# A change to a kernel

A Trainium2 kernel in raw Bass. Each change is traced through the code before it is run; then its result is given, and at the end why.

## The inputs

From the reference program:

~~~python
kernel_name = 'mk_flamingo_gated_d1_seqx_r8_929d22'
~~~

The reference program's inputs, by name, type and shape:

~~~text
x: float32 [8, 128, 128]
ctx_1024: float32 [8, 128, 128]
g_xattn: float32 [1]
g_ffn: float32 [1]
L0_xattn_Wk: float32 [128, 128]
L0_xattn_Wv: float32 [128, 128]
L0_xattn_bv: float32 [128]
L0_xattn_Wq: float32 [128, 128]
L0_xattn_bq: float32 [128]
L0_xattn_Wo: float32 [128, 128]
L0_xattn_bo: float32 [128]
L0_ffn_router_w: float32 [128, 16]
L0_ffn_expert_bias: float32 [16]
L0_ffn_shared_w1: float32 [1, 128, 512]
L0_ffn_shared_w2: float32 [1, 128, 512]
L0_ffn_shared_w3: float32 [1, 512, 128]
L0_ffn_routed_w1: float32 [16, 128, 128]
L0_ffn_routed_w2: float32 [16, 128, 128]
L0_ffn_routed_w3: float32 [16, 128, 128]
~~~

## The kernel

This version passes the check below. Parts that the changes do not touch are left out, as marked.

~~~python
from contextlib import ExitStack
import concourse.bass as bass
from concourse import mybir
F32 = mybir.dt.float32
BF16 = mybir.dt.bfloat16
I32 = mybir.dt.int32
U32 = mybir.dt.uint32
ALU = mybir.AluOpType
ACT = mybir.ActivationFunctionType
AX = mybir.AxisListType.X
P = 128
def flamingo_block(
    nc: bass.Bass,
    x: bass.AP,
    ctx_in: bass.AP,
    attn_params: bass.AP,
    row_params: bass.AP,
    shared_w: bass.AP,
    routed_w: bass.AP,
    out: bass.AP,
):
    B, S, D = x.shape
    E = routed_w.shape[0]
    H = shared_w.shape[1] // 3
    HJ = H // P
    G = B // 2
    SCALE = float(D) ** -0.5
    EPS = 1e-5
    TOP = 2
    PLACES = 8
    DENSE = TOP
    SHARED = G * HJ
    FIRST = SHARED
    PLACED = FIRST + G
    SECOND = PLACED + PLACES // 2
    CHUNKS = SECOND + G
    assert S == P and D == P and B == 8 and E == 16
    UP_BANK = (7, 6, 1)
    SUM_BANK = (4, 3)
    Y_BANK = (5, 0, 2)
    with ExitStack() as stack:
        def sb(name, shape, dt=F32):
            return stack.enter_context(nc.sbuf_tensor(name, shape, dt))
        def sem(name):
            return stack.enter_context(nc.semaphore(name))
        bank = [stack.enter_context(nc.psum_tensor(f"bank{i}", [P, 512], F32)) for i in range(8)]
        x_sb = sb("x_sb", [P, B, D])
        ctx_sb = sb("ctx_sb", [P, B, D])
        params = sb("params", [P, 4 * D + 2 + E])
        wo_sb, wq_sb, wk_sb, wv_sb = (params[:, m * D:(m + 1) * D] for m in range(4))
        bq_col, bv_col = params[:, 4 * D:4 * D + 1], params[:, 4 * D + 1:4 * D + 2]
        rw_sb = params[:, 4 * D + 2:4 * D + 2 + E]
        rows = sb("rows", [P, D + E + 2])
        bo_rows, ebias, gains = rows[:, 0:D], rows[:, D:D + E], rows[:, D + E:D + E + 2]
        shared_sb = sb("shared_sb", [P, 3 * H])
        w1s, w2s = shared_sb[:, 0:H], shared_sb[:, H:2 * H]
        w3s = shared_sb[:, 2 * H:3 * H].rearrange("p (j d) -> p j d", j=HJ)
        tile_w = sb("tile_w", [P, DENSE + PLACES, 3 * P])
        ident = sb("ident", [P, P])
# ... lines 60 to 93 left out
        x2n = sb("x2n", [P, B, D])
        x2nT = sb("x2nT", [P, B + 1, S])
        th = sb("th", [P, B, E])
        sel = sb("sel", [P, B, E])
# ... lines 98 to 122 left out
        silu_t = sb("silu_t", [P, 3, 256])
        hid = sb("hid", [P, 3, 256])
        acc = sb("acc", [P, B + 1, D])
        final = sb("final", [P, B, D])
        rest_w = sb("rest_w", [P, 2, 3 * P])
        rest_silu = sb("rest_silu", [P, 512])
# ... lines 129 to 176 left out
        x2n_turned = sem("x2n_turned")
        x2nT_ready = sem("x2nT_ready")
        rw_ready = sem("rw_ready")
        logitsT_done = sem("logitsT_done")
        logitsT_ready = sem("logitsT_ready")
        logits_done = sem("logits_done")
        th_ready = sem("th_ready")
        route_step = sem("route_step")
        onehot_ready = sem("onehot_ready")
        counts_done = sem("counts_done")
        chosen_ready = sem("chosen_ready")
        gates_ready = sem("gates_ready")
        dense_hot_ready = sem("dense_hot_ready")
        dense_part_ready = sem("dense_part_ready")
        dense_expert_ready = sem("dense_expert_ready")
        places_ready = sem("places_ready")
        count_ready = sem("count_ready")
        up_done = sem("up_done")
        silu_ready = sem("silu_ready")
        hid_ready = sem("hid_ready")
        down_done = sem("down_done")
        acc_ready = sem("acc_ready")
        final_ready = sem("final_ready")
        rest_w_loaded = [sem(f"rest_w_loaded{i}") for i in range(2)]
        rest_up_done = sem("rest_up_done")
        rest_silu_ready = sem("rest_silu_ready")
        rest_hid_ready = sem("rest_hid_ready")
        rest_down_done = sem("rest_down_done")
        rest_added = sem("rest_added")
        block = stack.enter_context(nc.Block())
        x_dram = x.rearrange("b s d -> s b d")
        c_dram = ctx_in.rearrange("b s d -> s b d")
        o_dram = out.rearrange("b s d -> s b d")
        def twos(g):
            return slice(2 * g, 2 * g + 2)
        LOADS = (slice(0, 2), slice(2, 4), slice(4, 8))
        def load_of(g):
            return min(g, 2)
        def split(ap):
            return ap[:, 0:256].rearrange("p (b s) -> p b s", b=2)
        @block.sync
        def _(sp):
# ... lines 219 to 224 left out
            def load_expert(i, e):
                sp.dma_start(tile_w[:, i, :], routed_w[bass.ds(e, 1), :, :].rearrange("e p f -> (e p) f")).then_inc(w_loaded[i], 16)
# ... lines 227 to 238 left out
            for g in range(G):
                sp.wait_ge(final_ready, g + 1)
                sp.dma_start(o_dram[:, twos(g), :], final[:, twos(g), :]).then_inc(stored, 16)
            sp.wait_ge(count_ready, 1)
            pairs = sp.value_load(pair_count[0:1, 0:1], min_val=0, max_val=B * E)
            with sp.If(pairs > PLACES):
# ... lines 245 to 248 left out
                sp.wait_ge(rest_added, 2 * E)
                sp.dma_start(o_dram, final[:, :, :]).then_inc(stored, 16)
                sp.wait_ge(stored, 16 * (G + 1))
            with sp.Else():
                sp.wait_ge(stored, 16 * G)
        @block.gpsimd
        def _(pool):
# ... lines 256 to 262 left out
            pool.iota(expert_index[:, :], pattern=[[1, E]], base=0, channel_multiplier=0,
                      allow_small_or_imprecise_dtypes=True).then_inc(route_consts_ready, 1)
            pool.iota(expert_back[:, :], pattern=[[-1, E]], base=E - 1, channel_multiplier=0,
                      allow_small_or_imprecise_dtypes=True).then_inc(route_consts_ready, 1)
            pool.iota(pair_back[:, :, :], pattern=[[-1, B * E]], base=B * E, channel_multiplier=0,
                      allow_small_or_imprecise_dtypes=True).then_inc(route_consts_ready, 1)
            pool.memset(gates[:, B * E:B * E + 1], 0.0).then_inc(route_consts_ready, 1)
            pool.memset(x2nT[:, B, :], 0.0).then_inc(route_consts_ready, 1)
            pool.memset(rw_wide[:, :], 0.0).then_inc(rw_ready, 1)
            pool.memset(acc[:, B, :], 0.0).then_inc(route_consts_ready, 1)
            def inverse_deviation(g):
                pool.wait_ge(var_ready, g + 1)
                pool.tensor_tensor(rstd[:, 0, twos(g)], var_eps[:, 0, twos(g)], neg_half[:, :], ALU.pow).then_inc(rstd_ready, 1)
            def normalise(g):
                pool.wait_ge(rstd_ready, g + 1)
                for b in (2 * g, 2 * g + 1):
                    pool.tensor_scalar(xn[:, b, :], x_sb[:, b, :], mean_var[:, 0, b, 0:1], rstd[:, 0, b:b + 1],
                                       ALU.subtract, ALU.mult).then_inc(xn_ready[g], 1)
            def inverse_deviation2(g):
                pool.wait_ge(var2_ready, g + 1)
                pool.tensor_tensor(rstd[:, 1, twos(g)], var_eps[:, 1, twos(g)], neg_half[:, :], ALU.pow).then_inc(rstd2_ready, 1)
            def normalise2(g):
                pool.wait_ge(rstd2_ready, g + 1)
                for b in (2 * g, 2 * g + 1):
                    pool.tensor_scalar(x2n[:, b, :], x2[:, b, :], mean_var[:, 1, b, 0:1], rstd[:, 1, b:b + 1],
                                       ALU.subtract, ALU.mult).then_inc(x2n_ready[g], 1)
            def add_bias(g):
                pool.wait_ge(bias_ready, 1)
                pool.wait_ge(x_loaded[load_of(g)], 16)
                pool.tensor_tensor(xb[:, twos(g), :], x_sb[:, twos(g), :], bias_rows[:, None, :].to_broadcast([P, 2, D]), ALU.add)\
                    .then_inc(xb_ready[g], 1)
# ... lines 294 to 316 left out
            pool.wait_ge(th_ready, 1)
            pool.tensor_scalar(scored[:, :, :], th[:, :, :], half_gain[:, 0:1], half_gain[:, 0:1], ALU.mult, ALU.add)\
                .then_inc(chosen_ready, 1)
            pool.wait_ge(onehot_ready, TOP)
            pool.tensor_tensor(chosen[:, :, :], onehot[:, 0, :, :], onehot[:, 1, :, :], ALU.add).then_inc(chosen_ready, 1)
            pool.wait_ge(chosen_ready, 2)
            pool.wait_ge(route_consts_ready, 5)
            pool.tensor_tensor(gates[:, 0:B * E].rearrange("p (b e) -> p b e", b=B), chosen[:, :, :], scored[:, :, :], ALU.mult)\
                .then_inc(gates_ready, 1)
            pool.wait_ge(gates_ready, 1)
            pool.wait_ge(dense_hot_ready, 1)
            for i in range(DENSE):
                pool.tensor_tensor(dense_part[:, i, :, :], gates[:, 0:B * E].rearrange("p (b e) -> p b e", b=B),
                                   dense_hot[:, i:i + 1, :].to_broadcast([P, B, E]), ALU.mult).then_inc(dense_part_ready, 1)
        @block.scalar
        def _(act):
            act.dma_start(params[:, D:4 * D + 2 + E], attn_params[:, D:4 * D + 2 + E]).then_inc(params_loaded, 16)
            act.dma_start(wo_sb, attn_params[:, 0:D]).then_inc(wo_loaded, 16)
            act.dma_start(rows[:, :], row_params.to_broadcast([P, D + E + 2])).then_inc(rows_loaded, 16)
            nc.scalar.preload_act_table(ACT.Exp)
            def copy_ctx(g, src):
                act.wait_ge(ctx_turned, g + 1)
                nc.scalar.copy(ctxT[:, twos(g), :], split(src)).then_inc(ctxT_ready[g], 1)
            def copy_x(g, src):
                act.wait_ge(xn_turned, g + 1)
                nc.scalar.activation(xnT[:, twos(g), :], split(src), ACT.Identity, bias=1.0).then_inc(xnT_ready[g], 1)
            def copy_h(g, src):
                act.wait_ge(h_done, g + 1)
                nc.scalar.copy(h[:, twos(g), :], split(src)).then_inc(h_ready[g], 1)
            def copy_values(g, src):
                act.wait_ge(vo_done, g + 1)
                nc.scalar.copy(vo[:, twos(g), :], split(src)).then_inc(vo_ready[g], 1)
            def softmax(g, src):
                act.wait_ge(max_ready, g + 1)
                for i in range(2):
                    b = 2 * g + i
                    nc.scalar.activation(probs[:, b, :], src[:, i * S:(i + 1) * S], ACT.Exp, bias=neg_max[:, b:b + 1],
                                         accum_out=row_sum[:, b:b + 1]).then_inc(probs_ready, 1)
            def copy_probs(g, src):
                act.wait_ge(probs_turned, g + 1)
                nc.scalar.copy(probsT[:, twos(g), :], split(src)).then_inc(probsT_ready[g], 1)
            def copy_x2(g, src):
                act.wait_ge(x2n_turned, g + 1)
                nc.scalar.copy(x2nT[:, twos(g), :], split(src)).then_inc(x2nT_ready, 1)
            def copy_logits(src):
                act.wait_ge(logitsT_done, 1)
                nc.scalar.copy(logitsT[:, :], src[:, 0:256]).then_inc(logitsT_ready, 1)
            def squash(src):
                act.wait_ge(logits_done, 1)
                nc.scalar.activation(th[:, :, :].rearrange("p (g b) e -> p g b e", b=2),
                                     src[:, 0:256].rearrange("p (b g e) -> p g b e", b=2, g=G)[:, :, :, 0:E], ACT.Tanh, scale=0.5)\
                    .then_inc(th_ready, 1)
            def silu(k):
                act.wait_ge(up_done, k + 1)
                if k >= 3:
                    act.wait_ge(hid_ready, k - 2)
                nc.scalar.activation(silu_t[:, k % 3, :], bank[UP_BANK[k % 3]][:, 0:256], ACT.Silu).then_inc(silu_ready, 1)
            copy_ctx(0, bank[1])
            act.wait_ge(rows_loaded, 16)
            nc.scalar.activation(tanh_g[:, :], gains, ACT.Tanh).then_inc(tanh_ready, 1)
            act.wait_ge(tanh_ready, 1)
            act.wait_ge(wo_turned, 1)
            nc.scalar.mul(woT[:, :], bank[2][:, 0:D], tanh_g[:, 0:1]).then_inc(woT_ready, 1)
            copy_h(0, bank[0])
            copy_x(0, bank[1])
            act.wait_ge(vo_w_done, 1)
            nc.scalar.copy(vo_w[:, :], bank[3][:, 0:D]).then_inc(vo_w_ready, 1)
            copy_ctx(1, bank[6])
            softmax(0, bank[5])
            copy_ctx(2, bank[0])
            copy_probs(0, bank[3])
            copy_values(1, bank[2])
# ... lines 389 to 416 left out
            squash(bank[0])
            for k in range(9, CHUNKS):
                silu(k)
            act.wait_ge(count_ready, 1)
            pairs = act.value_load(pair_count[0:1, 0:1], min_val=0, max_val=B * E)
            with act.If(pairs > PLACES):
                for k in range(2 * E):
                    act.wait_ge(rest_up_done, k + 1)
                    if k >= 1:
                        act.wait_ge(rest_hid_ready, k)
                    nc.scalar.activation(rest_silu[:, :], bank[7][:, :], ACT.Silu).then_inc(rest_silu_ready, 1)
        @block.vector
        def _(dve):
            steps = [0]
            def step(ins):
                ins.then_inc(route_step, 1)
                steps[0] += 1
                dve.wait_ge(route_step, steps[0])
            stat_steps = [0]
            def moments(n, src, g, ready):
                for b in (2 * g, 2 * g + 1):
                    nc.vector.bn_stats(stats[:, n, b, :], src[:, b, :]).then_inc(stats_step, 1)
                for b in (2 * g, 2 * g + 1):
                    stat_steps[0] += 1
                    dve.wait_ge(stats_step, stat_steps[0])
                    nc.vector.bn_aggr(mean_var[:, n, b, :], stats[:, n, b, :]).then_inc(stats_step, 1)
                stat_steps[0] += 2
                dve.wait_ge(stats_step, stat_steps[0])
                nc.vector.tensor_scalar(var_eps[:, n, twos(g)], mean_var[:, n, twos(g), 1], EPS, None, ALU.add).then_inc(ready, 1)
            def moments_x(g):
                dve.wait_ge(x_loaded[load_of(g)], 16)
                moments(0, x_sb, g, var_ready)
            def normalise(g):
                dve.wait_ge(rstd_ready, g + 1)
                for b in (2 * g, 2 * g + 1):
                    nc.vector.tensor_scalar(xn[:, b, :], x_sb[:, b, :], mean_var[:, 0, b, 0:1], rstd[:, 0, b:b + 1],
                                            ALU.subtract, ALU.mult).then_inc(xn_ready[g], 1)
            def copy_x(g, src):
                dve.wait_ge(xn_turned, g + 1)
                nc.vector.tensor_scalar(xnT[:, twos(g), :], split(src), 1.0, None, ALU.add).then_inc(xnT_ready[g], 1)
            def copy_values(g, src):
                dve.wait_ge(vo_done, g + 1)
                nc.vector.tensor_copy(vo[:, twos(g), :], split(src)).then_inc(vo_ready[g], 1)
            def copy_h(g, src):
                dve.wait_ge(h_done, g + 1)
                nc.vector.tensor_copy(h[:, twos(g), :], split(src)).then_inc(h_ready[g], 1)
            def maximum(g, src):
                dve.wait_ge(scores_done, g + 1)
                nc.vector.tensor_reduce(neg_max[:, twos(g)], split(src), AX, ALU.max, negate=True).then_inc(max_ready, 1)
            def invert(g):
                dve.wait_ge(probs_ready, 2 * g + 2)
                nc.vector.reciprocal(inv_sum[:, twos(g)], row_sum[:, twos(g)]).then_inc(inv_ready, 1)
            def residual(g, src):
                dve.wait_ge(pv_done, g + 1)
                dve.wait_ge(inv_ready, g + 1)
                dve.wait_ge(xb_ready[g], 1)
                for i in range(2):
                    b = 2 * g + i
                    nc.vector.scalar_tensor_tensor(x2[:, b, :], src[:, i * D:(i + 1) * D], inv_sum[:, b:b + 1], xb[:, b, :],
                                                   ALU.mult, ALU.add).then_inc(x2_ready, 1)
            def moments_x2(g):
                dve.wait_ge(x2_ready, 2 * g + 2)
                moments(1, x2, g, var2_ready)
            def normalise2(g):
                dve.wait_ge(rstd2_ready, g + 1)
                for b in (2 * g, 2 * g + 1):
                    nc.vector.tensor_scalar(x2n[:, b, :], x2[:, b, :], mean_var[:, 1, b, 0:1], rstd[:, 1, b:b + 1],
                                            ALU.subtract, ALU.mult).then_inc(x2n_ready[g], 1)
            def weigh():
                dve.wait_ge(th_ready, 1)
                dve.wait_ge(route_consts_ready, 8)
                step(nc.vector.scalar_tensor_tensor(sel[:, :, :], th[:, :, :], 0.5, ebias_half[:, None, :].to_broadcast([P, B, E]),
                                                    ALU.mult, ALU.add))
                for b in range(B):
                    last = nc.vector.max(top_values[:, b, :], sel[:, b, :])
                step(last)
            def choose():
                for b in range(B):
                    last = nc.vector.max_index(top_index[:, b, :], top_values[:, b, :], sel[:, b, :])
                step(last)
            def mark():
                for k in range(TOP):
                    nc.vector.tensor_tensor(onehot[:, k, :, :], expert_index[:, None, :].to_broadcast([P, B, E]),
                                            top_index[:, :, k:k + 1].to_broadcast([P, B, E]), ALU.is_equal).then_inc(onehot_ready, 1)
            counts = bank[5][:, 0:B * E]
            def pick_dense():
                dve.wait_ge(counts_done, 1)
                step(nc.vector.reduce_sum(total[:, :], counts.rearrange("p (b e) -> p e b", b=B), AX))
                step(nc.vector.scalar_tensor_tensor(expert_key[:, :], total[:, :], float(E), expert_back[:, :], ALU.mult, ALU.add))
                step(nc.vector.max(dense_key[:, :], expert_key[:, :]))
                step(nc.vector.tensor_copy(dense_bits[:, :], dense_key[:, 0:DENSE]))
                nc.vector.tensor_scalar(dense_expert[:, :], dense_bits[:, :], E - 1, E - 1, ALU.bitwise_and, ALU.bitwise_xor)\
                    .then_inc(dense_expert_ready, 1)
                nc.vector.tensor_tensor(dense_hot[:, :, :], expert_key[:, None, :].to_broadcast([P, DENSE, E]),
                                        dense_key[:, 0:DENSE, None].to_broadcast([P, DENSE, E]), ALU.is_equal).then_inc(dense_hot_ready, 1)
            def pick_places():
                nc.vector.tensor_scalar(sparse[:, :], expert_key[:, :], dense_key[:, DENSE - 1:DENSE], None, ALU.is_lt)
                step(nc.vector.scalar_tensor_tensor(pair_used[:, :, :], counts.rearrange("p (b e) -> p b e", b=B), 0.0, pair_back[:, :, :],
                                                    ALU.is_gt, ALU.mult))
                step(nc.vector.tensor_tensor(pair_key[:, :, :], pair_used[:, :, :], sparse[:, None, :].to_broadcast([P, B, E]), ALU.mult))
                step(nc.vector.max(place_key[:, :], pair_key[:, :, :].rearrange("p b e -> p (b e)")))
                step(nc.vector.tensor_scalar(place_gate[:, :], place_key[:, :], -1.0, float(B * E), ALU.mult, ALU.add))
                nc.vector.tensor_scalar(place_expert[:, :], place_gate[:, :], E - 1, None, ALU.bitwise_and).then_inc(places_ready, 1)
                nc.vector.tensor_scalar(place_block[:, :], place_gate[:, :], E.bit_length() - 1, P.bit_length() - 1,
                                        ALU.logical_shift_right, ALU.logical_shift_left).then_inc(places_ready, 2)
            def count_pairs():
                step(nc.vector.tensor_scalar(pair_flag[:, :, :], pair_key[:, :, :], 0.0, None, ALU.is_gt))
                with nc.allow_low_precision(reason="whole numbers up to 128"):
                    nc.vector.reduce_sum(pair_count[:, :], pair_flag[:, :, :].rearrange("p b e -> p (b e)"), AX).then_inc(count_ready, 1)
            def gate_dense():
                dve.wait_ge(dense_part_ready, DENSE)
                step(nc.vector.reduce_sum(dense_gate[:, :], dense_part[:, :, :, :].rearrange("p i b e -> p (i b) e"), AX))
            def share(k):
                dve.wait_ge(silu_ready, k + 1)
                if k >= 3:
                    dve.wait_ge(down_done, k - 2)
                nc.vector.tensor_tensor(hid[:, k % 3, :], silu_t[:, k % 3, :], bank[UP_BANK[k % 3]][:, 256:512], ALU.mult)\
                    .then_inc(hid_ready, 1)
            acc_steps = [0]
            def sum_shared(t):
                dve.wait_ge(down_done, 2 * HJ * (t + 1))
                acc_steps[0] += 1
                nc.vector.scalar_tensor_tensor(acc[:, 4 * t:4 * t + 4, :].rearrange("p b d -> p (b d)"), bank[SUM_BANK[t]][:, :], tanh_g[:, 1:2],
                                               x2[:, 4 * t:4 * t + 4, :].rearrange("p b d -> p (b d)"), ALU.mult, ALU.add).then_inc(acc_ready, 1)
            def add_first(g):
                k = FIRST + g
                dve.wait_ge(down_done, k + 1)
                dve.wait_ge(acc_ready, acc_steps[0])
                for i in range(2):
                    b = 2 * g + i
                    nc.vector.scalar_tensor_tensor(acc[:, b, :], bank[Y_BANK[k % 3]][:, i * D:(i + 1) * D], dense_gate[:, b:b + 1], acc[:, b, :],
                                                   ALU.mult, ALU.add).then_inc(acc_ready, 1)
                acc_steps[0] += 2
            def add_second(g):
                k = SECOND + g
                dve.wait_ge(down_done, k + 1)
                dve.wait_ge(acc_ready, acc_steps[0])
                for i in range(2):
                    b = 2 * g + i
                    last = nc.vector.scalar_tensor_tensor(final[:, b, :], bank[Y_BANK[k % 3]][:, i * D:(i + 1) * D],
                                                          dense_gate[:, B + b:B + b + 1], acc[:, b, :], ALU.mult, ALU.add)
                last.then_inc(final_ready, 1)
            moments_x(0)
            dve.wait_ge(kq_done, 1)
            step(nc.vector.reduce_sum(kq_sum[:, :], bank[0][:, 0:D], AX))
            step(nc.vector.tensor_scalar(kq_shift[:, :], bank[0][:, D:D + 1], kq_sum[:, 0:1], SCALE / D, ALU.subtract, ALU.mult))
            nc.vector.tensor_scalar(kq[:, :], bank[0][:, 0:D], SCALE, kq_shift[:, 0:1], ALU.mult, ALU.add).then_inc(kq_ready, 1)
            normalise(0)
            dve.wait_ge(consts_ready, 2)
            nc.vector.tensor_scalar(bv_mat[:, :], ones_mat[:, :], bv_col, None, ALU.mult).then_inc(bv_ready, 1)
            moments_x(1)
            moments_x(2)
            maximum(0, bank[5])
            dve.wait_ge(bias_done, 1)
            dve.wait_ge(tanh_ready, 1)
            dve.wait_ge(rows_loaded, 16)
            nc.vector.scalar_tensor_tensor(bias_rows[:, :], bo_rows, tanh_g[:, 0:1], bank[4][:, 0:D], ALU.mult, ALU.add).then_inc(bias_ready, 1)
            moments_x(3)
            invert(0)
# ... lines 576 to 591 left out
            moments_x2(1)
            share(0)
            share(1)
            residual(2, bank[0])
            share(2)
            moments_x2(2)
            residual(3, bank[0])
            moments_x2(3)
            for k in range(3, 9):
                share(k)
            weigh()
            share(9)
            choose()
            mark()
            share(10)
            pick_dense()
            share(11)
            share(12)
            pick_places()
            count_pairs()
            share(13)
            gate_dense()
            sum_shared(0)
            share(14)
            share(15)
            share(FIRST)
            share(FIRST + 1)
            sum_shared(1)
            for g in range(G):
                add_first(g)
                share(FIRST + 2 + g)
            _, gate_at = nc.values_load_multi_w_load_instructions(
                place_gate[0:1, :], engines=[mybir.EngineType.DVE], min_val=0, max_val=B * E,
                skip_runtime_bounds_check_because="a place of 129")
            _, block_at = nc.values_load_multi_w_load_instructions(
                place_block[0:1, :], engines=[mybir.EngineType.DVE], min_val=0, max_val=B * P,
                skip_runtime_bounds_check_because="a block of nine")
            acc_flat = acc[:, :, :].rearrange("p b d -> p (b d)")
            def add_places(q):
                k = PLACED + q
                dve.wait_ge(down_done, k + 1)
                for i in range(2):
                    j = 2 * q + i
                    dve.wait_ge(acc_ready, acc_steps[0])
                    place = acc_flat[:, bass.ds(block_at[j], D)]
                    nc.vector.scalar_tensor_tensor(place, bank[Y_BANK[k % 3]][:, i * D:(i + 1) * D], gates[:, bass.ds(gate_at[j], 1)], place,
                                                   ALU.mult, ALU.add).then_inc(acc_ready, 1)
                    acc_steps[0] += 1
            for q in range(PLACES // 2):
                add_places(q)
                share(PLACED + 2 + q)
            for g in range(G):
                if g == 1:
                    share(SECOND + 3)
                add_second(g)
                if g == 0:
                    share(SECOND + 2)
            pairs = dve.value_load(pair_count[0:1, 0:1], min_val=0, max_val=B * E)
            with dve.If(pairs > PLACES):
                nc.vector.tensor_scalar(left[:, :, :], pair_key[:, :, :], place_key[:, 7:8], None, ALU.is_lt)
                step(nc.vector.tensor_tensor(left_gates[:, :, :], gates[:, 0:B * E].rearrange("p (b e) -> p b e", b=B),
                                             sparse[:, None, :].to_broadcast([P, B, E]), ALU.mult))
                step(nc.vector.tensor_tensor(left_gates[:, :, :], left_gates[:, :, :], left[:, :, :], ALU.mult))
                dve.wait_ge(stored, 16 * G)
                for k in range(2 * E):
                    e, t = k // 2, k % 2
                    dve.wait_ge(rest_silu_ready, k + 1)
                    if k >= 1:
                        dve.wait_ge(rest_down_done, k)
                    nc.vector.tensor_tensor(rest_hid[:, :], rest_silu[:, :], bank[6][:, :], ALU.mult).then_inc(rest_hid_ready, 1)
                    dve.wait_ge(rest_down_done, k + 1)
                    if k >= 2:
                        dve.wait_ge(rest_added, k - 1)
                    for b in range(4 * t, 4 * t + 4):
                        last = nc.vector.scalar_tensor_tensor(final[:, b, :], bank[5][:, (b % 4) * D:(b % 4 + 1) * D], left_gates[:, b, e:e + 1],
                                                              final[:, b, :], ALU.mult, ALU.add)
                    last.then_inc(rest_added, 1)
        @block.tensor
        def _(pe):
            def keep_busy(n, spare):
                ones = nc.const_aps.tensor(1.0, [P, 512], BF16)
                for _ in range(n):
                    nc.tensor.matmul(bank[spare][:, :], ones[:, 0:P], ones, start=True, stop=True)
            def turn_ctx(g, dst):
                pe.wait_ge(ctx_loaded[load_of(g)], 16)
                for i in range(2):
                    last = nc.tensor.transpose(dst[:, i * P:(i + 1) * P], ctx_sb[:, 2 * g + i, :], ident[:, :])
                last.then_inc(ctx_turned, 1)
            def turn_x(g, dst):
                pe.wait_ge(xn_ready[g], 2)
                for i in range(2):
                    last = nc.tensor.transpose(dst[:, i * P:(i + 1) * P], xn[:, 2 * g + i, :], ident[:, :])
                last.then_inc(xn_turned, 1)
            def keys(g, dst):
                pe.wait_ge(ctxT_ready[g], 1)
                nc.tensor.matmul(dst[:, 0:256], kq[:, :], ctxT[:, twos(g), :], start=True, stop=True).then_inc(h_done, 1)
            def values(g, dst):
                pe.wait_ge(ctxT_ready[g], 1)
                for i in range(2):
                    last = nc.tensor.matmul(dst[:, i * P:(i + 1) * P], ctxT[:, 2 * g + i, :], vo_w[:, :], start=True, stop=True)
                last.then_inc(vo_done, 1)
            def score(g, dst):
                pe.wait_ge(xnT_ready[g], 1)
                pe.wait_ge(h_ready[g], 1)
                for i in range(2):
                    last = nc.tensor.matmul(dst[:, i * P:(i + 1) * P], xnT[:, 2 * g + i, :], h[:, 2 * g + i, :], start=True, stop=True)
                last.then_inc(scores_done, 1)
            def turn_probs(g, dst):
                for i in range(2):
                    pe.wait_ge(probs_ready, 2 * g + i + 1)
                    last = nc.tensor.transpose(dst[:, i * P:(i + 1) * P], probs[:, 2 * g + i, :], ident[:, :])
                last.then_inc(probs_turned, 1)
            def attend(g, dst):
                pe.wait_ge(probsT_ready[g], 1)
                pe.wait_ge(vo_ready[g], 1)
                for i in range(2):
                    last = nc.tensor.matmul(dst[:, i * P:(i + 1) * P], probsT[:, 2 * g + i, :], vo[:, 2 * g + i, :], start=True, stop=True)
                last.then_inc(pv_done, 1)
            def turn_x2(g, dst):
                for i in range(2):
                    pe.wait_ge(x2n_ready[g], i + 1)
                    last = nc.tensor.transpose(dst[:, i * P:(i + 1) * P], x2n[:, 2 * g + i, :], ident[:, :])
                last.then_inc(x2n_turned, 1)
            def route(dst):
                pe.wait_ge(rw_ready, 2)
                pe.wait_ge(x2nT_ready, G)
                for g in range(G):
                    last = nc.tensor.matmul(dst[32 * g:32 * g + 32, 0:256], rw_wide[:, :], x2nT[:, twos(g), :], start=True, stop=True,
                                            tile_position=(0, 32 * g))
                last.then_inc(logitsT_done, 1)
            def turn_logits(dst):
                pe.wait_ge(logitsT_ready, 1)
                for i in range(2):
                    last = nc.tensor.transpose(dst[:, i * P:(i + 1) * P], logitsT[:, i * P:(i + 1) * P], ident[:, :])
                last.then_inc(logits_done, 1)
            def up(k, w1, w2, g):
                if k >= 3:
                    pe.wait_ge(hid_ready, k - 2)
                dst = bank[UP_BANK[k % 3]]
                nc.tensor.matmul(dst[:, 0:256], w1, x2nT[:, twos(g), :], start=True, stop=True)
                nc.tensor.matmul(dst[:, 256:512], w2, x2nT[:, twos(g), :], start=True, stop=True).then_inc(up_done, 1)
            def share_up(k):
                g, j = k // HJ, k % HJ
                pe.wait_ge(x2nT_ready, g + 1)
                up(k, w1s[:, j * P:(j + 1) * P], w2s[:, j * P:(j + 1) * P], g)
            def share_down(k):
                g, j = k // HJ, k % HJ
                pe.wait_ge(hid_ready, k + 1)
                dst = bank[SUM_BANK[g // 2]]
                for i in range(2):
                    c = 2 * (g % 2) + i
                    last = nc.tensor.matmul(dst[:, c * P:(c + 1) * P], hid[:, k % 3, i * P:(i + 1) * P], w3s[:, j, :],
                                            start=(j == 0 and c == 0), stop=(j == HJ - 1), skip_group_check=True)
                last.then_inc(down_done, 1)
            def dense_up(n, g):
                pe.wait_ge(w_loaded[n], 16)
                up((FIRST, SECOND)[n] + g, tile_w[:, n, 0:P], tile_w[:, n, P:2 * P], g)
            def dense_down(n, g):
                k = (FIRST, SECOND)[n] + g
                pe.wait_ge(hid_ready, k + 1)
                dst = bank[Y_BANK[k % 3]]
                for i in range(2):
                    last = nc.tensor.matmul(dst[:, i * D:(i + 1) * D], hid[:, k % 3, i * P:(i + 1) * P], tile_w[:, n, 2 * P:3 * P],
                                            start=True, stop=True)
                last.then_inc(down_done, 1)
            keep_busy(8, 4)
            pe.wait_ge(params_loaded, 16)
            nc.tensor.matmul(bank[0][:, 0:D], wk_sb, wq_sb, start=True, stop=True)
            nc.tensor.matmul(bank[0][:, D:D + 1], wk_sb, bq_col, start=True, stop=True).then_inc(kq_done, 1)
            pe.wait_ge(ident_ready, 1)
            turn_ctx(0, bank[1])
            pe.wait_ge(wo_loaded, 16)
            nc.tensor.transpose(bank[2][:, 0:D], wo_sb, ident[:, :]).then_inc(wo_turned, 1)
            pe.wait_ge(kq_ready, 1)
            keys(0, bank[0])
            turn_x(0, bank[1])
            pe.wait_ge(bv_ready, 1)
            pe.wait_ge(woT_ready, 1)
            nc.tensor.matmul(bank[4][:, 0:D], bv_mat[:, :], woT[:, :], start=True, stop=True).then_inc(bias_done, 1)
            nc.tensor.matmul(bank[3][:, 0:D], wv_sb, woT[:, :], start=True, stop=True).then_inc(vo_w_done, 1)
            turn_ctx(1, bank[6])
            score(0, bank[5])
            pe.wait_ge(vo_w_ready, 1)
# ... lines 775 to 838 left out
            for i in range(TOP):
                last = nc.tensor.matmul(bank[5][:, 0:B * E], ones_bf[:, :], onehot[:, i, :, :].rearrange("p b e -> p (b e)"),
                                        start=(i == 0), stop=(i == TOP - 1))
            last.then_inc(counts_done, 1)
            share_down(9)
            for k in range(12, SHARED):
                share_up(k)
                share_down(k - 2)
            dense_up(0, 0)
            share_down(SHARED - 2)
            dense_up(0, 1)
            share_down(SHARED - 1)
            dense_up(0, 2)
            pe.wait_ge(places_ready, 3)
            pe.wait_ge(count_ready, 1)
            dense_down(0, 0)
            dense_up(0, 3)
            dense_down(0, 1)
            _, block_at = nc.values_load_multi_w_load_instructions(
                place_block[0:1, :], engines=[mybir.EngineType.PE], min_val=0, max_val=B * P,
                skip_runtime_bounds_check_because="a block of nine")
            x2nT_flat = x2nT[:, :, :].rearrange("p b s -> p (b s)")
            def place_up(q):
                k = PLACED + q
                pe.wait_ge(hid_ready, k - 2)
                dst = bank[UP_BANK[k % 3]]
                for i in range(2):
                    j = 2 * q + i
                    pe.wait_ge(w_loaded[DENSE + j], 16)
                    xt = x2nT_flat[:, bass.ds(block_at[j], S)]
                    nc.tensor.matmul(dst[:, i * P:(i + 1) * P], tile_w[:, DENSE + j, 0:P], xt, start=True, stop=True)
                    last = nc.tensor.matmul(dst[:, (2 + i) * P:(3 + i) * P], tile_w[:, DENSE + j, P:2 * P], xt, start=True, stop=True)
                last.then_inc(up_done, 1)
            def place_down(q):
                k = PLACED + q
                pe.wait_ge(hid_ready, k + 1)
                pe.wait_ge(acc_ready, 2 + 2 * (G + q - 2))
                dst = bank[Y_BANK[k % 3]]
                for i in range(2):
                    last = nc.tensor.matmul(dst[:, i * D:(i + 1) * D], hid[:, k % 3, i * P:(i + 1) * P], tile_w[:, DENSE + 2 * q + i, 2 * P:3 * P],
                                            start=True, stop=True)
                last.then_inc(down_done, 1)
            place_up(0)
            dense_down(0, 2)
            place_up(1)
            pe.wait_ge(acc_ready, 2 + 2)
            dense_down(0, 3)
            for q in range(PLACES // 2):
                if q + 2 < PLACES // 2:
                    place_up(q + 2)
                else:
                    dense_up(1, q + 2 - PLACES // 2)
                place_down(q)
            for g in range(G):
                if g + 2 < G:
                    dense_up(1, g + 2)
                if g < 3:
                    pe.wait_ge(acc_ready, 2 + 2 * (G + PLACES // 2 + g - 2))
                else:
                    pe.wait_ge(final_ready, 1)
                dense_down(1, g)
            pairs = pe.value_load(pair_count[0:1, 0:1], min_val=0, max_val=B * E)
            with pe.If(pairs > PLACES):
                pe.wait_ge(final_ready, G)
                for k in range(2 * E):
                    e, t = k // 2, k % 2
                    w = rest_w[:, e % 2, :]
                    pe.wait_ge(rest_w_loaded[e % 2], 16 * (e // 2 + 1))
                    if k >= 1:
                        pe.wait_ge(rest_hid_ready, k)
                    xt = x2nT[:, 4 * t:4 * t + 4, :]
                    nc.tensor.matmul(bank[7][:, :], w[:, 0:P], xt, start=True, stop=True)
                    nc.tensor.matmul(bank[6][:, :], w[:, P:2 * P], xt, start=True, stop=True).then_inc(rest_up_done, 1)
                    pe.wait_ge(rest_hid_ready, k + 1)
                    if k >= 1:
                        pe.wait_ge(rest_added, k)
                    for i in range(4):
                        last = nc.tensor.matmul(bank[5][:, i * D:(i + 1) * D], rest_hid[:, i * P:(i + 1) * P], w[:, 2 * P:3 * P], start=True, stop=True)
                    last.then_inc(rest_down_done, 1)
_INS = ['x', 'ctx_1024']
def kernel(**inputs):
# ... lines 920 to 925 left out
    for name in _INS:
        a = _np.ascontiguousarray(inputs[name])
        arrays[f"in_{name}_dram"] = a
        args.append(nc.dram_tensor(f"in_{name}_dram", a.shape, _mybir.dt.from_np(a.dtype), kind="ExternalInput").ap())
# ... lines 930 to 941 left out
    for name, a in packed.items():
        arrays[f"in_{name}_dram"] = a
        args.append(nc.dram_tensor(f"in_{name}_dram", a.shape, _mybir.dt.from_np(a.dtype), kind="ExternalInput").ap())
    shape = inputs["x"].shape
    args.append(nc.dram_tensor("out_0_dram", shape, _mybir.dt.float32, kind="ExternalOutput").ap())
    flamingo_block(nc, *args)
    r = _run(nc, [arrays], core_ids=[0])
    return r.results[0]["out_0_dram"]
~~~

## The check

Each version is built for the chip and then run in the instruction-level simulator with its race detector on. The run must end, and the outputs must be finite and agree with the reference within bounds. A version can fail by a data race, a semaphore race, a deadlock, NaN or inf, wrong values, a read of memory that it has not written, or a refusal by the build. The simulator fills memory that was never written with NaN and refuses most reads of bytes that still belong to an earlier tile. The race detector takes semaphore waits and drains, with what follows from them, as order. Queue order serves between TensorE's matmuls and transposes, except in the row-tile case below; on another engine it does not order a compute instruction's write after an earlier compute instruction's read, whatever the distance. It also counts as data races, when nothing orders them, two engines on one PSUM bank and 32-partition quadrant, reads included; two matmuls from different row tiles of one tiling mode into one bank and quadrant; and two Pool instructions in which different Q7 cores both read or both write the same 16 partitions, the cores being counted from each operand's start partition. A wait on an engine's compute instruction covers its earlier compute instructions. Most reads of SBUF or PSUM bytes last written under another tensor's name are refused, padding included.

## Change 1, to the kernel above

~~~diff
--- before.py
+++ after.py
@@ -192,6 +192,7 @@
         places_ready = sem("places_ready")
         count_ready = sem("count_ready")
         up_done = sem("up_done")
+        gate_side_done = sem("gate_side_done")
         silu_ready = sem("silu_ready")
         hid_ready = sem("hid_ready")
         down_done = sem("down_done")
@@ -367,7 +368,10 @@
                                      src[:, 0:256].rearrange("p (b g e) -> p g b e", b=2, g=G)[:, :, :, 0:E], ACT.Tanh, scale=0.5)\
                     .then_inc(th_ready, 1)
             def silu(k):
-                act.wait_ge(up_done, k + 1)
+                if k < SECOND:
+                    act.wait_ge(up_done, k + 1)
+                else:
+                    act.wait_ge(gate_side_done, k - SECOND + 1)
                 if k >= 3:
                     act.wait_ge(hid_ready, k - 2)
                 nc.scalar.activation(silu_t[:, k % 3, :], bank[UP_BANK[k % 3]][:, 0:256], ACT.Silu).then_inc(silu_ready, 1)
@@ -528,8 +532,15 @@
                 step(nc.vector.reduce_sum(dense_gate[:, :], dense_part[:, :, :, :].rearrange("p i b e -> p (i b) e"), AX))
             def share(k):
                 dve.wait_ge(silu_ready, k + 1)
+                if k >= SECOND:
+                    dve.wait_ge(up_done, k + 1)
                 if k >= 3:
                     dve.wait_ge(down_done, k - 2)
+                if k == CHUNKS - 1:
+                    for i in range(2):
+                        nc.vector.tensor_tensor(hid[:, k % 3, i * P:(i + 1) * P], silu_t[:, k % 3, i * P:(i + 1) * P],
+                                                bank[UP_BANK[k % 3]][:, (2 + i) * P:(3 + i) * P], ALU.mult).then_inc(hid_ready, 1)
+                    return
                 nc.vector.tensor_tensor(hid[:, k % 3, :], silu_t[:, k % 3, :], bank[UP_BANK[k % 3]][:, 256:512], ALU.mult)\
                     .then_inc(hid_ready, 1)
             acc_steps = [0]
@@ -549,9 +560,12 @@
                 acc_steps[0] += 2
             def add_second(g):
                 k = SECOND + g
-                dve.wait_ge(down_done, k + 1)
                 dve.wait_ge(acc_ready, acc_steps[0])
                 for i in range(2):
+                    if g < G - 1:
+                        dve.wait_ge(down_done, k + 1)
+                    else:
+                        dve.wait_ge(down_done, k + 1 + i)
                     b = 2 * g + i
                     last = nc.vector.scalar_tensor_tensor(final[:, b, :], bank[Y_BANK[k % 3]][:, i * D:(i + 1) * D],
                                                           dense_gate[:, B + b:B + b + 1], acc[:, b, :], ALU.mult, ALU.add)
@@ -641,11 +655,9 @@
                 add_places(q)
                 share(PLACED + 2 + q)
             for g in range(G):
-                if g == 1:
-                    share(SECOND + 3)
                 add_second(g)
-                if g == 0:
-                    share(SECOND + 2)
+                if g + 2 < G:
+                    share(SECOND + 2 + g)
             pairs = dve.value_load(pair_count[0:1, 0:1], min_val=0, max_val=B * E)
             with dve.If(pairs > PLACES):
                 nc.vector.tensor_scalar(left[:, :, :], pair_key[:, :, :], place_key[:, 7:8], None, ALU.is_lt)
@@ -728,7 +740,9 @@
                 if k >= 3:
                     pe.wait_ge(hid_ready, k - 2)
                 dst = bank[UP_BANK[k % 3]]
-                nc.tensor.matmul(dst[:, 0:256], w1, x2nT[:, twos(g), :], start=True, stop=True)
+                first = nc.tensor.matmul(dst[:, 0:256], w1, x2nT[:, twos(g), :], start=True, stop=True)
+                if k >= SECOND:
+                    first.then_inc(gate_side_done, 1)
                 nc.tensor.matmul(dst[:, 256:512], w2, x2nT[:, twos(g), :], start=True, stop=True).then_inc(up_done, 1)
             def share_up(k):
                 g, j = k // HJ, k % HJ
@@ -748,12 +762,13 @@
                 up((FIRST, SECOND)[n] + g, tile_w[:, n, 0:P], tile_w[:, n, P:2 * P], g)
             def dense_down(n, g):
                 k = (FIRST, SECOND)[n] + g
-                pe.wait_ge(hid_ready, k + 1)
                 dst = bank[Y_BANK[k % 3]]
                 for i in range(2):
+                    pe.wait_ge(hid_ready, k + 1 + (i if k == CHUNKS - 1 else 0))
                     last = nc.tensor.matmul(dst[:, i * D:(i + 1) * D], hid[:, k % 3, i * P:(i + 1) * P], tile_w[:, n, 2 * P:3 * P],
                                             start=True, stop=True)
-                last.then_inc(down_done, 1)
+                    if i == 1 or k == CHUNKS - 1:
+                        last.then_inc(down_done, 1)
             keep_busy(8, 4)
             pe.wait_ge(params_loaded, 16)
             nc.tensor.matmul(bank[0][:, 0:D], wk_sb, wq_sb, start=True, stop=True)
@@ -890,13 +905,13 @@
                     dense_up(1, q + 2 - PLACES // 2)
                 place_down(q)
             for g in range(G):
-                if g + 2 < G:
-                    dense_up(1, g + 2)
                 if g < 3:
                     pe.wait_ge(acc_ready, 2 + 2 * (G + PLACES // 2 + g - 2))
                 else:
                     pe.wait_ge(final_ready, 1)
                 dense_down(1, g)
+                if g + 2 < G:
+                    dense_up(1, g + 2)
             pairs = pe.value_load(pair_count[0:1, 0:1], min_val=0, max_val=B * E)
             with pe.If(pairs > PLACES):
                 pe.wait_ge(final_ready, G)
~~~

### Trace

1. The hunks in order.
   - A new semaphore `gate_side_done`.
   - `silu(k)`: for k >= SECOND it waits on `gate_side_done >= k - SECOND + 1` instead of `up_done >= k + 1`. It touches bank[UP_BANK[k % 3]], columns 0:256.
   - `share(k)`: for k >= SECOND there is an added wait on `up_done`. For k = CHUNKS - 1 the multiply is cut in two halves with one `hid_ready` each.
   - `add_second(g)`: the `down_done` wait moves inside the loop. For g = 3 it takes two counts.
   - The DVE tail loop: the order becomes add_second(g), then share(SECOND + 2 + g).
   - `up`: the first matmul increments `gate_side_done` for k >= SECOND.
   - `dense_down`: the `hid_ready` wait moves inside the loop. For the last chunk each matmul waits for its own half and increments `down_done`.
   - The PE tail loop: dense_up(1, g + 2) now follows dense_down(1, g).

2. Constants. G = 4. The printed calls share(15), then share(FIRST), and `SHARED = G * HJ` give HJ = 4 and FIRST = 16. So PLACED = 20, SECOND = 24 and CHUNKS = 28. UP_BANK is (7, 6, 1): chunk 24 uses bank 7, 25 bank 6, 26 bank 1 and 27 bank 7. Y_BANK is (5, 0, 2): chunk 24 uses bank 5, 25 bank 0, 26 bank 2 and 27 bank 5.

3. Counts of `gate_side_done`. Only `up` with k >= 24 increments it, once each on the PE queue. silu(24) waits for 1 and silu(27) for 4. The k in `up` is `(FIRST, SECOND)[n] + g`, and dense_up(1, g) runs for g = 0..3, giving 24..27. place_up does not call `up`, and chunks 20..23 still use `up_done`. The counts agree.

4. Can the reordered tails deadlock?
   - PE: at q = 2 it issues dense_up(1,0), at q = 3 dense_up(1,1), then place_down(3). Then g = 0 waits `acc_ready >= 14`, `hid_ready >= 25`, runs down 24, and up 26 waits `hid_ready >= 24`. g = 1 waits 16 and `hid_ready >= 26`, runs down 25, and up 27 waits `hid_ready >= 25`. g = 2 waits 18 and 27. g = 3 waits `final_ready >= 1`, then `hid_ready >= 28` and 29.
   - DVE: add_places(3) brings `acc_ready` to 2 + 8 + 8 = 18, then share(25) gives `hid_ready` 26. add_second(0) needs `down_done >= 25`, which down 24 gives. share(26) needs `up_done >= 27`, from up 26, which PE issues after down 24. add_second(1) needs 26, from down 25. share(27) needs `up_done >= 28`, from up 27 after down 25. add_second(2) needs 27. add_second(3) needs 28, then 29.
   - ACT: silu(26) waits `hid_ready >= 24` and silu(27) waits 25, both available.
   - Every wait is met by an earlier event, so there is no cycle.

5. Are the halves of chunk 27 indexed properly? share(27) writes hid[:, 0, 0:128] from silu_t[:, 0, 0:128] and bank 7 columns 256:384, then the second half from columns 384:512. `up` put w1's 256 results in 0:256 and w2's in 256:512. The halves match. dense_down's i = 0 reads hid 0:128 after `hid_ready` 28, and i = 1 reads 128:256 after 29. The DVE write of the second half can overlap the PE read of the first, but the bytes are disjoint and SBUF has no bank rule of that kind. The buffer hid[:, 0] was last read by down 24, and share(27) waits `down_done >= 25`. That closes.

6. Does silu(24) touch bank 7 while PE does?
   - PE issues `first = nc.tensor.matmul(dst[:, 0:256], ...)` with `first.then_inc(gate_side_done, 1)`. Next comes `nc.tensor.matmul(dst[:, 256:512], ...)` into the same bank 7 on all 128 partitions, with `then_inc(up_done, 1)`.
   - ACT waits `gate_side_done >= 1` and `hid_ready >= 22`, then reads `bank[UP_BANK[0]][:, 0:256]`.
   - The value hid_ready 22 comes from share(21). It is also what `up(24)` waits for before its first matmul, so it says nothing about the second matmul.
   - No remaining ACT wait follows from `up_done >= 25`. The added `dve.wait_ge(up_done, k + 1)` stands in share, after `silu_ready`, so it orders DVE only.
   - In the other direction, the second matmul has no wait on `silu_ready`; PE simply goes on.
   - The pair is therefore unordered: a PE write to bank 7 columns 256:512 and an ACT read of columns 0:256, in all four quadrants.

7. Does the disjointness of columns save it? The Trainium skill's page on PSUM states that TensorE writing and ScalarE reading one bank and 32-partition quadrant at once raises PSUM_COLLISION, disjoint columns included, and that a reader mostly gets wrong data. The check counts it as a data race. The second matmul directly follows the first on the queue, so the ACT read starts while it streams unless ACT is held elsewhere. ACT has nothing between silu(23) and silu(24) that must outlast it. The same holds for chunks 25 (bank 6), 26 (bank 1) and 27 (bank 7).

8. Is the DVE side of chunks 24 to 27 sound? share(k) waits both `silu_ready` and `up_done`, so DVE reads the bank after both other engines have finished with it. The next write, up(27) into bank 7, waits `hid_ready >= 25`, after share(24). That closes.

9. The split last down. dense_down(1, 3) has i = 0 write bank 5 columns 0:128 and increment `down_done` to 28. Then i = 1, after `hid_ready >= 29`, writes columns 128:256 of bank 5. DVE in add_second(3) waits `down_done >= 28` and reads bank 5 columns 0:128 at i = 0. It waits for 29 only before i = 1. Nothing makes the i = 1 matmul wait for that read, and nothing makes the read wait for the matmul. This is a second unordered pair on one bank and all quadrants, PE against DVE.

10. Bank 5 reuse from chunk 24: `final_ready >= 1` follows add_second(0)'s last instruction, covering its earlier read. This closes. In add_second(0..2), the `down_done` wait now follows the `acc_ready` wait but still precedes both bank reads, so it also closes. The stores and the rest block wait on `final_ready`, whose count remains four. The extra counts of `hid_ready` and `down_done` at the end have no later exact use.

11. Weighing. No cycle, no wrong index and no illegal operand was found. The fault met first is silu(24) reading bank 7 with the second up matmul of chunk 24 unordered against it, present on every schedule as a missing order. The bank 5 pair in the last down comes later. The forecast is a data race by PSUM bank conflict.

Verdict before the run: it fails with a data race (chance of passing: 3 in 100).

### Result

The version failed with a data race.

~~~text
PsumBankConflict: PSUM bank conflict (core 0): Activation READ(bank7) and the earlier PE WRITE(bank7) both use PSUM bank 7, partitions 0-31, and nothing orders them: the earlier instruction is PE instruction #183 and engine Activation is only synchronized with PE instructions through #182.
Prior Instruction I-1652 :  PE Matmult out=[dt.float32@bank7_set+256:[[512, 128], [1, 256]]] in=[dt.float32@x2nT_set:[[1152, 128], [1, 256]], dt.float32@tile_w_set+512:[[3840, 128], [1, 128]]] start_tensor_calc=True stop_tensor_calc=True tile_size=(128, 128) tile_position=(0, 0)  update:S[up_done]++1
Current Instruction I-406 : ACT Activation wait:S[hid_ready]>=22 out=[dt.float32@silu_t_set:[[768, 128], [1, 256]]] in=[dt.float32@bank7_set:[[512, 128], [1, 256]], 0, 1, 0] func=ActivationFunctionType.Silu  update:S[silu_ready]++1
~~~

## Trying a fix

Step 6 found this fault: I-406 is silu(24), waiting `hid_ready>=22` and reading bank7, while I-1652, PE #183, is the second matmul of `up(24)`, writing bank7+256; Activation is synchronized only through #182. Step 9's bank 5 pair needs the same separation by bank.

~~~diff
--- before.py
+++ after.py
@@ -537,10 +537,11 @@
                 if k >= 3:
                     dve.wait_ge(down_done, k - 2)
+                value = bank[SUM_BANK[k % 2]] if k >= SECOND else bank[UP_BANK[k % 3]]
                 if k == CHUNKS - 1:
                     for i in range(2):
                         nc.vector.tensor_tensor(hid[:, k % 3, i * P:(i + 1) * P], silu_t[:, k % 3, i * P:(i + 1) * P],
-                                                bank[UP_BANK[k % 3]][:, (2 + i) * P:(3 + i) * P], ALU.mult).then_inc(hid_ready, 1)
+                                                value[:, (2 + i) * P:(3 + i) * P], ALU.mult).then_inc(hid_ready, 1)
                     return
-                nc.vector.tensor_tensor(hid[:, k % 3, :], silu_t[:, k % 3, :], bank[UP_BANK[k % 3]][:, 256:512], ALU.mult)\
+                nc.vector.tensor_tensor(hid[:, k % 3, :], silu_t[:, k % 3, :], value[:, 256:512], ALU.mult)\
                     .then_inc(hid_ready, 1)
             acc_steps = [0]
@@ -568,5 +569,6 @@
                         dve.wait_ge(down_done, k + 1 + i)
                     b = 2 * g + i
-                    last = nc.vector.scalar_tensor_tensor(final[:, b, :], bank[Y_BANK[k % 3]][:, i * D:(i + 1) * D],
+                    src = bank[Y_BANK[(k + (i if k == CHUNKS - 1 else 0)) % 3]]
+                    last = nc.vector.scalar_tensor_tensor(final[:, b, :], src[:, i * D:(i + 1) * D],
                                                           dense_gate[:, B + b:B + b + 1], acc[:, b, :], ALU.mult, ALU.add)
                 last.then_inc(final_ready, 1)
@@ -744,5 +746,6 @@
                 if k >= SECOND:
                     first.then_inc(gate_side_done, 1)
-                nc.tensor.matmul(dst[:, 256:512], w2, x2nT[:, twos(g), :], start=True, stop=True).then_inc(up_done, 1)
+                value = bank[SUM_BANK[k % 2]] if k >= SECOND else dst
+                nc.tensor.matmul(value[:, 256:512], w2, x2nT[:, twos(g), :], start=True, stop=True).then_inc(up_done, 1)
             def share_up(k):
                 g, j = k // HJ, k % HJ
@@ -766,4 +769,6 @@
                 for i in range(2):
                     pe.wait_ge(hid_ready, k + 1 + (i if k == CHUNKS - 1 else 0))
+                    if k == CHUNKS - 1:
+                        dst = bank[Y_BANK[(k + i) % 3]]
                     last = nc.tensor.matmul(dst[:, i * D:(i + 1) * D], hid[:, k % 3, i * P:(i + 1) * P], tile_w[:, n, 2 * P:3 * P],
                                             start=True, stop=True)
~~~

Chunks 24 to 27 put the second product in banks 4, 3, 4, 3. Both shared sums were read before `acc_ready >= 8`, which precedes up(24); down 24 and down 25 wait for `hid_ready` 25 and 26 before each bank is reused. The last down uses banks 5 and 0, and `hid_ready >= 29` covers the read of bank 0 in add_second(1). No wait is added, so no new cycle. The risk is an unseen later use of banks 3 or 4, which looks small. Chance of passing: 91 in 100.

The patched version passed the check.

The run confirms that the version with both bank separations passes; it was not run on a chip. The patch cures the fault: all four early reads and the split last down stay, no wait is added, and only banks 3, 4 and 0 are taken up. No run tested the last-down hunk alone or reported the bank 5 pair, so that hunk rests on the code.

## Why change 1 failed

The deciding rule is the check's bank rule: two engines on one PSUM bank and 32-partition quadrant need an order, reads included and disjoint columns too. Before the change, `act.wait_ge(up_done, k + 1)` covered both matmuls. A run on the chip would be harmed when the two overlap: the Trainium skill's PSUM page reports PSUM_COLLISION and mostly wrong data for TensorE writing and ScalarE reading one bank and quadrant, even at disjoint columns.

The trace in hindsight. The forecast was right. Step 6 decided it, naming the pair that the message prints, and step 7 rightly refused disjoint columns as a defence. The result confirms step 6. It does not show the second fault of step 9, the last down's second matmul on bank 5 against the `add_second(3)` read of the first half. By the code that fault is real, and the patched version lacks it: the second half goes to bank 0, last read by `add_second(1)`, which stands before `share(27)` on the DVE queue and so before `hid_ready` 28.

To carry over. When the wait of a consumer on another engine is moved from the last to an earlier matmul of a group, check whether the later matmuls write a PSUM bank and 32-partition quadrant that the consumer reads. Disjoint columns do not help; the later product needs another bank or other quadrants, or some wait must order it against the read, as the old one did.
